# A change to a kernel

A Trainium2 kernel in raw Bass. Each change is traced through the code before it is run; then its result is given, and at the end why.

## The inputs

The reference program's inputs, by name, type and shape:

~~~text
x: float32 [8, 512, 256]
ctx_1024: float32 [8, 1024, 256]
mask_1x1xSxS2_bk1: bool [1, 1, 512, 1024]
L0_xattn_w_q: float32 [256, 1024]
L0_xattn_w_k: float32 [256, 1024]
L0_xattn_w_v: float32 [256, 1024]
L0_xattn_w_o: float32 [1024, 256]
L0_ffn_kernel: float32 [256, 256]
L0_ffn_bias: float32 [256]
L0_ffn_a: float32 [256, 16]
L0_ffn_b: float32 [16, 256]
~~~

## The kernel

This version passes the check below. Parts that the changes do not touch are left out, as marked.

~~~python
import concourse.bass as bass
from concourse import mybir
from contextlib import ExitStack
fp32 = mybir.dt.float32
fp16 = mybir.dt.float16
i32 = mybir.dt.int32
u8 = mybir.dt.uint8
ALU = mybir.AluOpType
ACT = mybir.ActivationFunctionType
AX = mybir.AxisListType
P = 128
EPS = 1e-5
# ... lines 13 to 17 left out
REST = WINDOW - P
GROUP = P // REST
WS = 64.0
def xattn_ffn(nc, x, ctx_in, mask, w_q, w_k, w_v, w_o, kern, bias, lora_a, lora_b, out):
    B, S, D = x.shape
    K = ctx_in.shape[1]
    HD = w_q.shape[1]
    DH = 64
    H = HD // DH
    R = lora_a.shape[1]
    ST, KT, DT, HT = S // P, K // P, D // P, HD // P
    NG = H // GROUP
# ... lines 30 to 32 left out
    xt_v = x.rearrange("b (t p) d -> (b t) p d", p=P)
    out_v = out.rearrange("b (t p) d -> b t p d", p=P)
    outt_v = out.rearrange("b (t p) d -> (b t) p d", p=P)
# ... lines 36 to 39 left out
    with es:
        def sb(name, shape, dt=fp32):
            return es.enter_context(nc.sbuf_tensor(name, shape, dt))
        def sem(name):
            return es.enter_context(nc.semaphore(name))
        ident = sb("ident", [P, P])
# ... lines 46 to 143 left out
        pT_hi = [f.take([GROUP + 1, P], fp16) for _ in range(2)]
        pT_lo = [f.take([GROUP + 1, P], fp16) for _ in range(2)]
        neg_max = f.take([2, GROUP])
        inv_sum = [f.take([GROUP]) for _ in range(2)]
        attn = [f.take([HD]) for _ in range(2)]
        oT_hi = f.take([HT, P], fp16)
        oT_lo = f.take([HT, P], fp16)
        x1 = f.take([D])
        x1b = f.take([D])
        x2 = f.take([D])
# ... lines 154 to 156 left out
        x_res, y = spare[:, 0:2], spare[:, 2:4]
# ... lines 158 to 162 left out
        t_mv = f.take([2])
        t_var = f.take([1])
        t_rstd = f.take([1])
        MIXED, FIRST, END, START, T0, T1, T2, SLOT, HEAD = 0, 1, 2, 3, 4, 5, 6, 8, 10
        KEEP, REST_KEEP = 11, 12
        ps_a = es.enter_context(nc.psum_tensor("ps_a", [P, 2, 1024], fp32))
        gp_s = ps_a
        ps_b = [es.enter_context(nc.psum_tensor(f"ps_b{i}", [P, 512], fp32)) for i in range(4)]
        gp_t = ps_b[0:2]
# ... lines 172 to 179 stand in the diff
        ffn_loaded = sem("ffn_loaded")
        mask_loaded = sem("mask_loaded")
        mask_cast = sem("mask_cast")
        counted = sem("counted")
# ... lines 184 to 230 left out
        item_hi = sem("item_hi")
        item_done = sem("item_done")
        k_moved = sem("k_moved")
        q_moved = [sem(f"q_moved{i}") for i in range(NG)]
# ... lines 235 to 237 left out
        turned = sem("turned")
        pT_hi_made = sem("pT_hi_made")
        pT_lo_made = sem("pT_lo_made")
        pv_made = sem("pv_made")
        attn_made = sem("attn_made")
        res_loaded = [sem(f"res_loaded{i}") for i in range(2)]
        t_var_made = sem("t_var_made")
        t_rstd_made = sem("t_rstd_made")
        x1b_made = sem("x1b_made")
        x2_made = sem("x2_made")
        out_made = sem("out_made")
        out_stored = [sem(f"out_stored{i}") for i in range(2)]
# ... lines 250 to 268 left out
        def item_evacuation(eng, kind, i, j, src, copy, scale_copy):
# ... lines 270 to 273 left out
            if kind == "q":
                return scale_copy(g_qT[:, i, :], src[:, :])
            if kind == "k":
                return copy(g_kT[:, i, j * 512:(j + 1) * 512], src[:, :])
# ... lines 278 to 332 stand in the diff
                return self.per_pair(PAIR_HI, items_before(self.k)[1] + i + more)
        def all_slots(eng, run):
            for k in range(LOOP_AT):
                run(Slot(k))
# ... lines 337 to 350 stand in the diff
                             (w_q, w_k, w_v, w_o)[i].rearrange("(t p) n -> p t n", p=P)).then_inc(raw_loaded[i], 16)
                if n == 0:
                    sp.dma_start(x_in, x_v[0]).then_inc(x_loaded, 16)
            def move_keys(s, done):
                sp.wait_ge(item_done, done)
                dst = f_k[1 - s.par].rearrange("p (m e) i k -> p m e (i k)", e=2)
                src = k_pair.rearrange("p m i k -> p m (i k)")
                for half in range(2):
                    for e in range(2):
                        sp.dma_start(dst[half * DH:(half + 1) * DH, :, e, :],
                                     src[e * DH:(e + 1) * DH, :, :]).then_inc(k_moved, 16)
            def move_queries(s, done, grp):
                sp.wait_ge(item_done, done)
                dst = f_q[1 - s.par].rearrange("p (m e) q -> p m e q", e=2)
                m = slice(GROUP // 2 * grp, GROUP // 2 * (grp + 1))
                for e in range(2):
                    own, other = slice(e * DH, (e + 1) * DH), slice((1 - e) * DH, (2 - e) * DH)
                    sp.dma_start(dst[own, m, e, :], q_pair_hi[own, m, :]).then_inc(q_moved[grp], 16)
                    sp.dma_start(dst[other, m, e, :], q_pair_lo[own, m, :]).then_inc(q_moved[grp], 16)
            s = Start()
            sp.wait_ge(gathered, 16 * 2 * B)
            sp.dma_start(c_in, c_all[:, 0]).then_inc(c_loaded, 16)
            sp.wait_ge(xn_made, ST)
# ... lines 374 to 400 stand in the diff
        def fast_pool(pool):
            for b in range(B):
                for j in range(2):
# ... lines 404 to 406 left out
            def norm(n):
                pool.wait_ge(ln_var_made, n)
                nc.gpsimd.tensor_tensor(ln_rstd, ln_var, neg_half[:, :], ALU.pow).then_inc(ln_rstd_made, 1)
# ... lines 410 to 420 stand in the diff
            for n, i in enumerate((1, 2, 0, 3)):
                act.wait_ge(raw_loaded[i], 16)
                nc.scalar.activation(w_hi[i], raw_w[i], ACT.Copy, scale=WS).then_inc(split_hi, 1)
            nc.scalar.activation(f_ffn_hi, ffn_w[:, :, :], ACT.Copy).then_inc(split_hi, 1)
            def item(s, i, name):
# ... lines 426 to 432 stand in the diff
                    ins = nc.scalar.activation(cT_hi[:, :, 0, P:WINDOW], src[:, :, 1, 0:P:GROUP], ACT.Copy)
# ... lines 434 to 440 stand in the diff
                        k_pair[:, a:z, 0, :],
                        bank[:, 0:(z - a) * WINDOW].rearrange("p (m k) -> p m k", m=z - a), ACT.Copy)
                elif kind == "v":
                    n = H // 2
                    ins = nc.scalar.activation(v_hi[par][:, n * j:n * (j + 1), 0:DH],
                                               bank[:, :].rearrange("p (h d) -> p h d", h=n), ACT.Copy,
                                               scale=span[:, KEEP:KEEP + 1])
                elif kind == "r":
                    src = bank[:, :].rearrange("p (g e d) -> p g e d", e=GROUP, d=DH)
                    for e in range(GROUP):
                        ins = nc.scalar.activation(vr_hi[par][:, 2 * j:2 * j + 2, e, 0:DH], src[:, :, e, :],
                                                   ACT.Copy, scale=span[:, REST_KEEP + e:REST_KEEP + e + 1])
                else:
                    if j % 2 == 0 and s.k >= 0:
                        act.wait_ge(q_moved[j // 2], s.batches(64, 64))
                    ins = nc.scalar.activation(q_pair_hi[:, j, :], bank[:, :], ACT.Copy)
                ins.then_inc(item_hi, 1)
            def exps(s):
                act.wait_ge(max_made, s.slots(1, 2))
                for h in range(GROUP):
                    ins = nc.scalar.activation(probs[(s.k + 1) % 2][:, :, h],
                                               p_scores[:, h // 2, h % 2 * WINDOW:(h % 2 + 1) * WINDOW], ACT.Exp,
                                               bias=neg_max[:, 1, h:h + 1], scale=F_EXP)
# ... lines 464 to 470 stand in the diff
                    m = slice(HT // 2 * int(name[1]), HT // 2 * (int(name[1]) + 1))
                    ins = nc.scalar.activation(oT_hi[:, m, :].rearrange("p t q -> p (t q)"), bank[:, :], ACT.Copy)
                ins.then_inc(item_hi, 1)
            s = Start()
            for i, name in enumerate(ALL_PROJ):
# ... lines 476 to 483 stand in the diff
                                         p_trans[:, 0:(GROUP + 1) * P], ACT.Copy).then_inc(pT_hi_made, 1)
# ... lines 485 to 494 stand in the diff
            def link(s, ins):
                links[0] += 1
                ins.then_inc(f_chain, 1)
                dve.wait_ge(f_chain, s.per_pair(PAIR_LINKS, links[0]))
            PAIR_LINKS = 2 * (NS * 2 + 2 * ST + 2)
# ... lines 500 to 506 stand in the diff
                nc.vector.tensor_scalar(v_hi[par][:, :, DH], ones_h[:, 0:H], span[:, KEEP:KEEP + 1], None, ALU.mult)
                for e in range(GROUP):
                    ins = nc.vector.tensor_scalar(vr_hi[par][:, :, e, DH], ones_h[:, 0:NG],
                                                  span[:, REST_KEEP + e:REST_KEEP + e + 1], None, ALU.mult)
            ins.then_inc(keep_made, 1)
            def norm_stats(s, t, n):
                dve.wait_ge(x_loaded, n)
                ins = nc.vector.bn_stats(ln_stats[:, t, :], x_in[:, t, :])
                if t == ST - 1:
                    link(s, ins)
            def norm_var(s):
# ... lines 518 to 521 left out
                nc.vector.tensor_scalar(ln_var, ln_mv[:, :, 1], EPS, None, ALU.add).then_inc(ln_var_made, 1)
            def norm_apply(t, n):
                dve.wait_ge(ln_rstd_made, n)
                nc.vector.tensor_scalar(xn[:, t, :], x_in[:, t, :], ln_mv[:, t, 0:1], ln_rstd[:, t:t + 1],
                                        ALU.subtract, ALU.mult).then_inc(xn_made, 1)
            def split_weight(n, i):
                dve.wait_ge(split_hi, n + 1)
                nc.vector.scalar_tensor_tensor(out=w_lo[i], in0=raw_w[i], scalar=WS, in1=w_hi[i], op0=ALU.mult,
                                               op1=ALU.subtract).then_inc(split_lo, 1)
            def item(s, i, name):
# ... lines 532 to 538 stand in the diff
                    ins = nc.vector.tensor_tensor(cT_lo[:, :, 0, P:WINDOW], src[:, :, 1, 0:P:GROUP],
                                                  cT_hi[:, :, 0, P:WINDOW], ALU.subtract)
# ... lines 541 to 547 stand in the diff
                        k_pair[:, a:z, 0, :], ALU.subtract)
                elif kind == "v":
                    n = H // 2
                    ins = nc.vector.scalar_tensor_tensor(
                        out=v_lo[par][:, n * j:n * (j + 1), 0:DH], in0=bank[:, :].rearrange("p (h d) -> p h d", h=n),
                        scalar=span[:, KEEP:KEEP + 1], in1=v_hi[par][:, n * j:n * (j + 1), 0:DH], op0=ALU.mult,
                        op1=ALU.subtract)
                elif kind == "r":
                    src = bank[:, :].rearrange("p (g e d) -> p g e d", e=GROUP, d=DH)
                    for e in range(GROUP):
                        ins = nc.vector.scalar_tensor_tensor(
                            out=vr_lo[par][:, 2 * j:2 * j + 2, e, 0:DH], in0=src[:, :, e, :],
                            scalar=span[:, REST_KEEP + e:REST_KEEP + e + 1],
                            in1=vr_hi[par][:, 2 * j:2 * j + 2, e, 0:DH], op0=ALU.mult, op1=ALU.subtract)
                else:
                    ins = nc.vector.tensor_tensor(q_pair_lo[:, j, :], bank[:, :], q_pair_hi[:, j, :], ALU.subtract)
                ins.then_inc(item_done, 1)
            def maxima(s):
                dve.wait_ge(scored, s.slots(1, 2))
# ... lines 567 to 579 left out
            for i, name in enumerate(ALL_PROJ):
                item(start, i, name)
                if i == 2:
                    split_weight(3, 3)
                    dve.wait_ge(split_hi, 5)
                    nc.vector.tensor_tensor(f_ffn_lo, ffn_w[:, :, :], f_ffn_hi, ALU.subtract).then_inc(split_lo, 1)
                    for t in range(ST):
                        norm_stats(start, t, 32)
                if i == 3:
                    norm_var(start)
                if i == 5:
# ... lines 591 to 601 stand in the diff
                    m = slice(HT // 2 * int(name[1]), HT // 2 * (int(name[1]) + 1))
                    nc.vector.tensor_tensor(oT_lo[:, m, :].rearrange("p t q -> p (t q)"), bank[:, :],
                                            oT_hi[:, m, :].rearrange("p t q -> p (t q)"), ALU.subtract) \
                        .then_inc(item_done, 1)
                elif name == "n":
                    nc.vector.tensor_tensor(x2T_lo.rearrange("p t q -> p (t q)"), bank[:, 0:D],
                                            x2T_hi.rearrange("p t q -> p (t q)"), ALU.subtract).then_inc(item_done, 1)
                elif name == "w":
                    dve.wait_ge(res_loaded[tile % 2], s.per_pair(16 * ST, 16 * (tile // 2 + 1)))
                    nc.vector.scalar_tensor_tensor(out=x1, in0=bank[:, 0:D], scalar=1.0 / (WS * WS),
                                                   in1=x_res[:, tile % 2], op0=ALU.mult, op1=ALU.add) \
                        .then_inc(item_done, 1)
                    dve.wait_ge(item_done, s.item(i, 1))
                    link(s, nc.vector.bn_stats(t_stats, x1))
                    nc.vector.memset(wait_slot[:, :], 0.0)
# ... lines 617 to 662 stand in the diff
                    loop_links.append(links[0])
                if s.k == LOOP_END:
                    assert links[0] - loop_links[0] == PAIR_LINKS, (links[0] - loop_links[0], PAIR_LINKS)
                    links[0] += PAIR_LINKS * ((LOOP_END - LOOP_AT) // (2 * NS) - 1)
                slot(s)
            all_slots(dve, counted_slot)
        def fast_pe(pe):
            def wt(i, half):
                return (w_hi, w_lo)[half][i].rearrange("p (t n) -> p t n", t=HT if i == 3 else DT)
            def halves(dst, terms, first=True, last=True):
                n = 3 * len(terms)
                for j, (a_hi, a_lo, b_hi, b_lo) in enumerate(terms):
                    for i, (a, c) in enumerate(((a_hi, b_hi), (a_hi, b_lo), (a_lo, b_hi))):
                        at = 3 * j + i
# ... lines 677 to 685 stand in the diff
                if kind == "c":
                    pe.wait_ge(c_loaded, s.batches(16, 32))
                    for d in range(DT):
                        for part in range(2):
                            mm = nc.tensor.transpose(bank[:, (2 * d + part) * P:(2 * d + part + 1) * P],
                                                     c_in[:, part, d * P:(d + 1) * P], ident[:, :])
                elif kind == "x":
                    pe.wait_ge(xn_made, s.batches(ST, 2 * ST))
# ... lines 694 to 700 stand in the diff
                                    [(wt(1, 0)[:, d, cols], wt(1, 1)[:, d, cols], cT_hi[:, d, 0, :],
                                      cT_lo[:, d, 0, :]) for d in range(DT)])
                elif kind == "q":
                    cols = slice(j * P, (j + 1) * P)
                    mm = halves(bank[:, :], [(wt(0, 0)[:, d, cols], wt(0, 1)[:, d, cols], xT_hi[:, d, :],
                                              xT_lo[:, d, :]) for d in range(DT)])
                else:
                    part = 0 if kind == "v" else 1
                    cols = slice(j * 512, (j + 1) * 512)
                    mm = halves(bank[:, :], [(cT_hi[:, d, part, 0:P], cT_lo[:, d, part, 0:P], wt(2, 0)[:, d, cols],
                                              wt(2, 1)[:, d, cols]) for d in range(DT)])
                mm.then_inc(item_made, 1)
            def scores(s):
                k = s.k + 1
                par, t, grp = k // NS % 2, k % NS // NG, k % NG
                if t == 0:
                    pe.wait_ge(q_moved[grp], s.per_pair(128, 64 * (k // NS + 1)))
                    if grp == 0:
                        pe.wait_ge(k_moved, s.per_pair(128, 64 * (k // NS + 1)))
# ... lines 720 to 728 left out
            for i, name in enumerate(ALL_PROJ):
                if name in ("k0", "v0", "q0"):
                    pe.wait_ge(split_lo, {"k0": 1, "v0": 2, "q0": 3}[name])
                item(start, i, name)
# ... lines 733 to 752 stand in the diff
                    pe.wait_ge(item_done, s.item(0))
                    mm = halves(bank[:, 0:D], [(x2T_hi[:, d, :], x2T_lo[:, d, :], f_ffn_hi[:, d, :],
# ... lines 755 to 762 stand in the diff
                    scores(s)
                if s.k < LAST:
                    if s.k >= 1:
                        pe.wait_ge(pT_lo_made, s.slots(1, 0))
                    pr = probs[s.k % 2]
                    for h in range(GROUP):
                        nc.tensor.transpose(p_trans[:, h * P:(h + 1) * P], pr[:, 0:P, h], ident[:, :])
                    nc.tensor.transpose(p_trans[:, GROUP * P:(GROUP + 1) * P],
# ... lines 771 to 786 stand in the diff
                    for e in range(GROUP):
                        h = grp * GROUP + e
                        mm = halves(dst[:, e * cols:(e + 1) * cols],
# ... lines 790 to 800 stand in the diff
            with sp.Fori(0, B) as b:
                sp.wait_ge(y_made, b * ST + 1)
                sp.dma_start(g_x[:, :, :], x_v[b]).then_inc(gx_loaded, 16)
                sp.dma_start(g_c[:, :, :], ctx_v[b]).then_inc(gc_loaded, 16)
                for t in range(ST):
                    sp.wait_ge(y_made, b * ST + (t + 2))
                    sp.dma_start(out_v[b, t], g_y[:, t % 2, :]).then_inc(y_stored[t % 2], 16)
            for i in range(2):
                sp.wait_ge(y_stored[i], 16 * (B * ST // 2 + 1))
        def general_pool(pool):
            nc.gpsimd.memset(g_v[:, :, :, DH:DH + 1], 1.0).then_inc(g_ones, 1)
            with pool.Fori(0, B) as b:
                pool.wait_ge(g_var, b * (ST + 1) + 1)
                nc.gpsimd.tensor_tensor(rstd[:, :], var_eps[:, :], neg_half[:, :], ALU.pow).then_inc(g_rstd, 1)
                for t in range(ST):
# ... lines 816 to 819 left out
                    nc.gpsimd.tensor_tensor(g_x1b[:, :], g_x1[:, :], bias_all[:, :], ALU.add).then_inc(g_x1b_made, 1)
        def general_act(act):
            act.sem_inc(y_stored[0], 16)
            act.sem_inc(y_stored[1], 16)
# ... lines 824 to 838 left out
        def general_dve(dve):
# ... lines 840 to 842 left out
            nc.vector.tensor_scalar(g_mask, g_mask, MASKED, None, ALU.mult).then_inc(g_setup, 1)
# ... lines 844 to 846 left out
            nc.vector.tensor_scalar(g_nan, g_nan, MASKED, 0.0, ALU.mult, ALU.mult).then_inc(g_setup, 1)
            dve.wait_ge(g_setup, 4)
            LINKS = ST + 1 + NU + ST * 2
            with dve.Fori(0, B) as b:
                chain[0] = 0
                base = b * LINKS
                def link(ins, apart=False):
                    chain[0] += 1
                    ins.then_inc(g_dve, 1)
                    dve.wait_ge(g_dve, base + chain[0])
                    if apart:
                        nc.vector.memset(wait_slot[:, :], 0.0)
# ... lines 859 to 865 left out
                nc.vector.tensor_scalar(var_eps[:, :], mean_var[:, :, 1], EPS, None, ALU.add).then_inc(g_var, 1)
                dve.wait_ge(g_rstd, b * (ST + 1) + 1)
                for t in range(ST):
                    nc.vector.tensor_scalar(g_xn[:, t, :], g_x[:, t, :], mean_var[:, t, 0:1], rstd[:, t:t + 1],
                                            ALU.subtract, ALU.mult).then_inc(g_xn_made, 1)
# ... lines 871 to 876 left out
                def mask_scores(u):
# ... lines 878 to 884 left out
                    nc.vector.tensor_scalar(g_max[:, 1:2], g_max[:, 0:1], -1.0, None, ALU.mult).then_inc(g_masked, 1)
                def norm_heads(u):
# ... lines 887 to 889 left out
                    nc.vector.reciprocal(g_inv[:, :], gp_o[:, DH:DH + 1]).then_inc(g_inv_made, 1)
                    dve.wait_ge(g_inv_made, b * NU + (u + 1))
                    nc.vector.tensor_scalar(g_o[:, h * DH:(h + 1) * DH], gp_o[:, 0:DH], g_inv[:, :],
                                            g_nan[:, u // H:u // H + 1], ALU.mult, ALU.add).then_inc(g_o_made, 1)
                mask_scores(0)
                for u in range(NU):
# ... lines 896 to 901 left out
                    if u % H == H - 1:
# ... lines 903 to 917 left out
                        nc.vector.tensor_scalar(g_x2[:, :], g_x1[:, :], mean_var[:, 0, 0:1], rstd[:, 0:1],
                                                ALU.subtract, ALU.mult).then_inc(g_x2_made, 1)
# ... lines 920 to 928 left out
        def general_pe(pe):
            pe.wait_ge(w_loaded, 64)
            pe.wait_ge(g_ones, 1)
            pe.sem_inc(g_item_dve, 1)
            pe.sem_inc(g_item_act, 1)
            pe.sem_inc(g_probs, 1)
            pe.sem_inc(g_masked, 1)
            pe.sem_inc(y_made, 1)
            pe.sem_inc(g_probsT, 1)
            pe.sem_inc(g_o_made, 1)
            with pe.Fori(0, B) as b:
                for n, (kind, i, j) in enumerate(ITEMS):
                    dst = gp_t[n % 2]
# ... lines 942 to 970 left out
                def scores(u):
                    t, h = u // H, u % H
                    lo = DH * (h % 2)
# ... lines 974 to 1032 left out
        def _(sp):
            sp.dma_start(mask_u8[:, :, :], mask_v).then_inc(mask_loaded, 16)
            path(sp, fast_sp, general_sp)
        @block.gpsimd
        def _(pool):
            nc.gpsimd.memset(ident[:, :], 0.0).then_inc(ident_made, 1)
# ... lines 1039 to 1055 left out
        def _(act):
# ... lines 1057 to 1065 left out
        def _(dve):
            steps = [0]
            def link(ins):
                steps[0] += 1
                ins.then_inc(setup_dve, 1)
                dve.wait_ge(setup_dve, steps[0])
# ... lines 1072 to 1132 left out
            dve.sem_inc(setup_done, 1)
            path(dve, fast_dve, general_dve)
        @block.tensor
        def _(pe):
# ... lines 1137 to 1177 left out
~~~

## The check

Each version is built for the chip and then run in the instruction-level simulator with its race detector on. The run must end, and the outputs must be finite and agree with the reference within bounds. A version can fail by a data race, a semaphore race, a deadlock, NaN or inf, wrong values, a read of memory that it has not written, or a refusal by the build. The simulator fills memory that was never written with NaN and refuses most reads of bytes that still belong to an earlier tile. The race detector takes semaphore waits and drains, with what follows from them, as order. Queue order serves between TensorE's matmuls and transposes, except in the row-tile case below; on another engine it does not order a compute instruction's write after an earlier compute instruction's read, whatever the distance. It also counts as data races, when nothing orders them, two engines on one PSUM bank and 32-partition quadrant, reads included; two matmuls from different row tiles of one tiling mode into one bank and quadrant; and two Pool instructions in which different Q7 cores both read or both write the same 16 partitions, the cores being counted from each operand's start partition. A wait on an engine's compute instruction covers its earlier compute instructions. Most reads of SBUF or PSUM bytes last written under another tensor's name are refused, padding included.

## Change 1, to the kernel above

~~~diff
--- before.py
+++ after.py
@@ -172,8 +172,8 @@
         gp_o, gp_w = ps_b[2], ps_b[3]
         p_scores = ps_a[:, 0, :].rearrange("p (i n) -> p i n", i=2)
         p_trans = ps_a[:, 1, :]
-        p_out = ps_b[0:2]
-        p_item = ps_b[2:4]
+        p_out = ps_b[0]
+        p_item = ps_b[1:4]
         ident_made = sem("ident_made")
         consts_made = sem("consts_made")
         w_loaded = sem("w_loaded")
@@ -278,55 +278,51 @@
             n = 512 // DH
             return copy(g_v[:, i, j * n:(j + 1) * n, 0:DH], src[:, :].rearrange("p (h d) -> p h d", h=n))
         NS = ST * NG
-        PROJ = [["c", "x0"], ["x1", "k0"], ["k1", "k2"], ["v0"], ["v1"], ["r0"], ["r1"]] + \
-               [[f"q{m}"] for m in range(HT)] + [[]] * (NS - 7 - HT)
-        EARLY = [[], ["o1"], [], []]
-        LATE = [["o0"], ["w"], ["n"], ["f"]]
-        K_TILES = [(0, 3), (3, 6), (6, 8)]
+        NT = B * ST
+        LAST = B * NS
+        SLOTS = LAST + 2 * NG - 1
+        LANES = 3
+        PROJ = [["c"], ["x0"], ["x1"], ["k0", "k1", "k2"],
+                ["k3"], ["v0"], [], ["v1", "r0"],
+                ["r1"], ["q0"], [], ["q1", "q2"],
+                ["q3"], ["q4"], ["q5"], ["q6", "q7"]]
+        LATE = [[("n", 2), ("o0", 1)], [("f", 2), ("o1", 1)], [("w", 1)], []]
+        K_TILES = 2
         ALL_PROJ = [i for slot in PROJ for i in slot]
-        TAIL_HI = ("o0", "o1", "n")
-        N_PROJ = len(ALL_PROJ)
-        LAST = B * NS
-        LOOP_AT, LOOP_END = NG, NG + 2 * NS * ((B - 2) // 2)
-        def batch_items(u, proj, tail):
-            n = hi = 0
-            for v in range(u):
-                if proj:
-                    n, hi = n + len(PROJ[v]), hi + len(PROJ[v])
-                if tail:
-                    n += len(EARLY[v % NG] + LATE[v % NG])
-                    hi += sum(i in TAIL_HI for i in EARLY[v % NG] + LATE[v % NG])
+        SPLIT = ("o0", "o1", "n")
+        LOOP_AT, LOOP_END = 2 * NG, 2 * NG + 2 * NS * ((B - 2) // 2)
+        def slot_items(k):
+            proj = PROJ[k % NS] if k < LAST - NS else []
+            late = [(name, k // NG - back) for name, back in LATE[k % NG] if 0 <= k // NG - back < NT]
+            return proj, late
+        def items_before(k):
+            n = hi = len(ALL_PROJ)
+            for j in range(k):
+                proj, late = slot_items(j)
+                n, hi = n + len(proj) + len(late), hi + len(proj) + sum(name in SPLIT for name, _ in late)
             return n, hi
-        def items_before(k):
-            def add(a, b):
-                return a[0] + b[0], a[1] + b[1]
-            if k < NG:
-                return add((N_PROJ, N_PROJ), batch_items(k, True, False))
-            first = add((N_PROJ, N_PROJ), batch_items(NG, True, False))
-            first = (first[0] - batch_items(NG, True, True)[0], first[1] - batch_items(NG, True, True)[1])
-            full = batch_items(NS, True, True)
-            whole = min(k // NS, B - 1)
-            first = (first[0] + whole * full[0], first[1] + whole * full[1])
-            return add(first, batch_items(k - whole * NS, whole < B - 1, True))
-        PAIR_ITEMS = 2 * batch_items(NS, True, True)[0]
-        PAIR_HI = 2 * batch_items(NS, True, True)[1]
+        PAIR_ITEMS, PAIR_HI = [items_before(LOOP_AT + 2 * NS)[i] - items_before(LOOP_AT)[i] for i in range(2)]
+        assert all(sum(map(len, slot_items(k))) <= LANES for k in range(SLOTS))
+        assert PAIR_ITEMS % LANES == 0
         class Slot:
             def __init__(self, k, turn=None):
                 self.k, self.turn = k, turn
                 self.u, self.batch, self.par = k % NS, k // NS, k // NS % 2
                 self.t, self.g = self.u // NG, self.u % NG
-                self.proj = PROJ[self.u] if k < LAST - NS else []
-                self.early, self.late = (EARLY[self.g], LATE[self.g]) if k >= NG else ([], [])
-                self.ahead = len(self.early)
+                self.proj, self.late = slot_items(k)
                 self.norm_ahead = k < LAST - 2 * NS
+            def before(self):
+                return Slot(self.k - 1, self.turn)
+            def bank(self, i):
+                return (items_before(self.k)[0] + i) % LANES
             def per_pair(self, n, first):
                 return first if self.turn is None else self.turn * n + first
             def slots(self, each, more=0):
                 return self.per_pair(2 * NS * each, self.k * each + more)
             def batches(self, each, more):
                 return self.per_pair(2 * each, self.batch * each + more)
-            def tiles(self, each, more):
-                return self.per_pair(2 * ST * each, (self.k // NG - 1) * each + more)
+            def tiles(self, tile, each, more):
+                return self.per_pair(2 * ST * each, tile * each + more)
             def item(self, i, more=0):
                 return self.per_pair(PAIR_ITEMS, items_before(self.k)[0] + i + more)
             def hi_item(self, i, more=0):
@@ -337,14 +333,16 @@
             with eng.Fori(0, (LOOP_END - LOOP_AT) // (2 * NS)) as turn:
                 for k in range(LOOP_AT, LOOP_AT + 2 * NS):
                     run(Slot(k, turn))
-            for k in range(LOOP_END, LAST + NG):
+            for k in range(LOOP_END, SLOTS):
                 run(Slot(k))
         class Start(Slot):
             def __init__(self):
-                self.k, self.turn, self.batch, self.par, self.proj, self.ahead = -1, None, -1, 1, ALL_PROJ, 0
+                self.k, self.turn, self.batch, self.par, self.proj = -1, None, -1, 1, ALL_PROJ
             def item(self, i, more=0):
                 return i + more
             hi_item = item
+            def bank(self, i):
+                return i % LANES
         def fast_sp(sp):
             for n, i in enumerate((1, 2, 0, 3)):
                 sp.dma_start(raw_w[i].rearrange("p (t n) -> p t n", t=HT if i == 3 else DT),
@@ -374,27 +372,27 @@
             sp.dma_start(x_in, x_v[1]).then_inc(x_loaded, 16)
             sp.wait_ge(item_made, 1)
             sp.dma_start(c_in, c_all[:, 1]).then_inc(c_loaded, 16)
-            move_keys(s, ALL_PROJ.index("k2") + 1)
+            move_keys(s, ALL_PROJ.index("k3") + 1)
             for grp in range(NG):
                 move_queries(s, ALL_PROJ.index(f"q{GROUP // 2 * (grp + 1) - 1}") + 1, grp)
             def slot(s):
-                if "k2" in s.proj:
-                    move_keys(s, s.item(s.ahead + 2))
-                if s.u == NG and s.norm_ahead:
+                if "k3" in s.proj:
+                    move_keys(s, s.item(len(s.proj)))
+                if s.u == 8 and s.norm_ahead:
                     sp.wait_ge(xn_made, s.batches(ST, 2 * ST))
                     sp.dma_start(x_in, x_v[s.per_pair(2, s.batch + 2)]).then_inc(x_loaded, 16)
                     sp.dma_start(c_in, c_all[:, s.per_pair(2, s.batch + 2)]).then_inc(c_loaded, 16)
-                if s.proj and s.proj[0] in [f"q{GROUP // 2 * (grp + 1) - 1}" for grp in range(NG)]:
-                    move_queries(s, s.item(s.ahead + 1), int(s.proj[0][1:]) // (GROUP // 2))
+                for grp in range(NG):
+                    if f"q{GROUP // 2 * (grp + 1) - 1}" in s.proj:
+                        move_queries(s, s.item(len(s.proj)), grp)
+                tile = s.k // NG
                 if s.g == 2 and s.k < LAST:
-                    if s.k >= LOOP_AT:
-                        sp.wait_ge(t_var_made, s.tiles(1, 1))
-                    sp.dma_start(x_res[:, s.k // NG % 2], xt_v[s.per_pair(2 * ST, s.k // NG)]) \
-                        .then_inc(res_loaded[s.k // NG % 2], 16)
-                if "f" in s.late:
-                    sp.wait_ge(out_made, s.tiles(1, 1))
-                    sp.dma_start(outt_v[s.per_pair(2 * ST, s.k // NG - 1)], y[:, (s.k // NG - 1) % 2]) \
-                        .then_inc(out_stored[(s.k // NG - 1) % 2], 16)
+                    if tile >= 2:
+                        sp.wait_ge(t_var_made, s.tiles(tile, 1, -1))
+                    sp.dma_start(x_res[:, tile % 2], xt_v[s.tiles(tile, 1, 0)]).then_inc(res_loaded[tile % 2], 16)
+                if s.g == 2 and tile >= 2:
+                    sp.wait_ge(out_made, s.tiles(tile, 1, -1))
+                    sp.dma_start(outt_v[s.tiles(tile, 1, -2)], y[:, tile % 2]).then_inc(out_stored[tile % 2], 16)
             all_slots(sp, slot)
             for i in range(2):
                 sp.wait_ge(out_stored[i], 16 * (B * ST // 2 + 1))
@@ -410,11 +408,12 @@
             norm(1)
             norm(2)
             def slot(s):
-                if "w" in s.late:
-                    pool.wait_ge(t_var_made, s.tiles(1, 2))
+                if s.g == 3 and NG <= s.k < LAST + NG:
+                    tile = s.k // NG - 1
+                    pool.wait_ge(t_var_made, s.tiles(tile, 1, 1))
                     nc.gpsimd.tensor_tensor(t_rstd, t_var, neg_half[:, 0:1], ALU.pow).then_inc(t_rstd_made, 1)
                     nc.gpsimd.tensor_tensor(x1b, x1, bias_all[:, :], ALU.add).then_inc(x1b_made, 1)
-                if s.u == 10 and s.norm_ahead:
+                if s.u == 11 and s.norm_ahead:
                     norm(s.batches(1, 3))
             all_slots(pool, slot)
         def fast_act(act):
@@ -426,7 +425,7 @@
                 par = 1 - s.par
                 kind, j = name[0], int(name[1:] or 0)
                 act.wait_ge(item_made, s.item(i, 1))
-                bank = p_item[made_parity(s, i)]
+                bank = p_item[s.bank(i)]
                 if kind == "c":
                     src = bank[:, :].rearrange("p (d t k) -> p d t k", d=DT, t=2)
                     nc.scalar.activation(cT_hi[:, :, :, 0:P], src, ACT.Copy)
@@ -434,7 +433,7 @@
                 elif kind == "x":
                     ins = nc.scalar.activation(xT_hi[:, j, :], bank[:, :], ACT.Copy)
                 elif kind == "k":
-                    a, z = K_TILES[j]
+                    a, z = K_TILES * j, K_TILES * (j + 1)
                     if j == 0 and s.k >= 0:
                         act.wait_ge(k_moved, s.batches(64, 64))
                     ins = nc.scalar.activation(
@@ -464,7 +463,7 @@
                 ins.then_inc(exp_made, 1)
             def tail_item(s, i, name):
                 act.wait_ge(item_made, s.item(i, 1))
-                bank = p_item[made_parity(s, i)]
+                bank = p_item[s.bank(i)]
                 if name == "n":
                     ins = nc.scalar.activation(x2T_hi.rearrange("p t q -> p (t q)"), bank[:, 0:D], ACT.Copy)
                 else:
@@ -476,8 +475,6 @@
                 item(s, i, name)
             exps(s)
             def slot(s):
-                for i, name in enumerate(s.early):
-                    tail_item(s, i, name)
                 if s.k < LAST:
                     act.wait_ge(turned, s.slots(1, 1))
                     nc.scalar.activation(pT_hi[s.k % 2].rearrange("p h q -> p (h q)"),
@@ -485,10 +482,10 @@
                 if s.k < LAST - 1:
                     exps(s)
                 for i, name in enumerate(s.proj):
-                    item(s, s.ahead + i, name)
-                for i, name in enumerate(s.late):
-                    if name in TAIL_HI:
-                        tail_item(s, s.ahead + len(s.proj) + i, name)
+                    item(s, i, name)
+                for i, (name, _) in enumerate(s.late):
+                    if name in SPLIT:
+                        tail_item(s, len(s.proj) + i, name)
             all_slots(act, slot)
         def fast_dve(dve):
             links = [0]
@@ -500,7 +497,6 @@
             start = Start()
             dve.sem_inc(out_stored[0], 16)
             dve.sem_inc(out_stored[1], 16)
-            dve.sem_inc(t_var_made, 1)
             for par in range(2):
                 nc.vector.memset(v_lo[par][:, :, DH], 0.0)
                 nc.vector.memset(vr_lo[par][:, :, :, DH], 0.0)
@@ -532,7 +528,7 @@
                 par = 1 - s.par
                 kind, j = name[0], int(name[1:] or 0)
                 dve.wait_ge(item_hi, s.hi_item(i, 1))
-                bank = p_item[made_parity(s, i)]
+                bank = p_item[s.bank(i)]
                 if kind == "c":
                     src = bank[:, :].rearrange("p (d t k) -> p d t k", d=DT, t=2)
                     nc.vector.tensor_tensor(cT_lo[:, :, :, 0:P], src, cT_hi[:, :, :, 0:P], ALU.subtract)
@@ -541,7 +537,7 @@
                 elif kind == "x":
                     ins = nc.vector.tensor_tensor(xT_lo[:, j, :], bank[:, :], xT_hi[:, j, :], ALU.subtract)
                 elif kind == "k":
-                    a, z = K_TILES[j]
+                    a, z = K_TILES * j, K_TILES * (j + 1)
                     ins = nc.vector.tensor_tensor(
                         k_pair[:, a:z, 1, :],
                         bank[:, 0:(z - a) * WINDOW].rearrange("p (m k) -> p m k", m=z - a),
@@ -591,11 +587,11 @@
                     for t in range(ST):
                         norm_apply(t, 2)
             maxima(start)
-            def tail_item(s, i, name):
-                tile = s.k // NG - 1
-                bank = p_item[made_parity(s, i)]
-                if name in TAIL_HI:
-                    dve.wait_ge(item_hi, s.hi_item(i, 1))
+            def tail_item(s, i, name, tile):
+                bank = p_item[s.bank(i)]
+                if name in SPLIT:
+                    split_before = sum(other in SPLIT for other, _ in s.late[:i - len(s.proj)])
+                    dve.wait_ge(item_hi, s.hi_item(len(s.proj) + split_before, 1))
                 else:
                     dve.wait_ge(item_made, s.item(i, 1))
                 if name[0] == "o":
@@ -617,46 +613,48 @@
                     link(s, nc.vector.bn_aggr(t_mv, t_stats))
                     nc.vector.tensor_scalar(t_var, t_mv[:, 1:2], EPS, None, ALU.add).then_inc(t_var_made, 1)
                 else:
-                    dve.wait_ge(x1b_made, s.tiles(1, 1))
+                    dve.wait_ge(x1b_made, s.tiles(tile, 1, 1))
                     dve.wait_ge(out_stored[tile % 2], s.per_pair(16 * ST, 16 * (tile // 2 + 1)))
                     nc.vector.tensor_tensor(y[:, tile % 2], bank[:, 0:D], x1b, ALU.add).then_inc(out_made, 1)
-                    dve.wait_ge(out_made, s.tiles(1, 1))
+                    dve.wait_ge(out_made, s.tiles(tile, 1, 1))
                     dve.sem_inc(item_done, 1)
             def slot(s):
-                for i, name in enumerate(s.early):
-                    tail_item(s, i, name)
+                if 2 <= s.k <= LAST + 1:
+                    k = s.k - 2
+                    out_bank = p_out[:, 0:GROUP * (DH + 1)].rearrange("p (h d) -> p h d", h=GROUP)
+                    dve.wait_ge(pv_made, s.slots(1, -1))
+                    link(s, nc.vector.reciprocal(inv_sum[k % 2], out_bank[:, :, DH]))
+                    nc.vector.tensor_tensor(
+                        attn[k // NG % 2][:, k % NG * GROUP * DH:(k % NG + 1) * GROUP * DH]
+                        .rearrange("p (h d) -> p h d", h=GROUP),
+                        out_bank[:, :, 0:DH], inv_sum[k % 2].unsqueeze(2).broadcast_to([P, GROUP, DH]), ALU.mult) \
+                        .then_inc(attn_made, 1)
                 if s.k < LAST - 1:
                     maxima(s)
+                if s.k >= 1:
+                    b = s.before()
+                    for i, name in enumerate(b.proj):
+                        item(b, i, name)
+                    for i, (name, tile) in enumerate(b.late):
+                        tail_item(b, len(b.proj) + i, name, tile)
+                for name, tile in s.late:
+                    if name == "n":
+                        dve.wait_ge(t_rstd_made, s.tiles(tile, 1, 1))
+                        nc.vector.tensor_scalar(x2, x1, t_mv[:, 0:1], t_rstd, ALU.subtract, ALU.mult) \
+                            .then_inc(x2_made, 1)
                 if s.k < LAST:
                     dve.wait_ge(pT_hi_made, s.slots(1, 1))
                     nc.vector.tensor_tensor(pT_lo[s.k % 2].rearrange("p h q -> p (h q)"),
                                             p_trans[:, 0:(GROUP + 1) * P],
                                             pT_hi[s.k % 2].rearrange("p h q -> p (h q)"), ALU.subtract) \
                         .then_inc(pT_lo_made, 1)
-                if "n" in s.late:
-                    dve.wait_ge(t_rstd_made, s.tiles(1, 1))
-                    nc.vector.tensor_scalar(x2, x1, t_mv[:, 0:1], t_rstd, ALU.subtract, ALU.mult) \
-                        .then_inc(x2_made, 1)
-                for i, name in enumerate(s.proj):
-                    item(s, s.ahead + i, name)
-                if 1 <= s.k <= LAST:
-                    k = s.k - 1
-                    out_bank = p_out[k % 2][:, 0:GROUP * (DH + 1)].rearrange("p (h d) -> p h d", h=GROUP)
-                    dve.wait_ge(pv_made, s.slots(1, 0))
-                    link(s, nc.vector.reciprocal(inv_sum[k % 2], out_bank[:, :, DH]))
-                    nc.vector.tensor_tensor(
-                        attn[k // NG % 2][:, k % NG * GROUP * DH:(k % NG + 1) * GROUP * DH]
-                        .rearrange("p (h d) -> p h d", h=GROUP),
-                        out_bank[:, :, 0:DH], inv_sum[k % 2].unsqueeze(2).broadcast_to([P, GROUP, DH]), ALU.mult) \
-                        .then_inc(attn_made, 1)
-                for i, name in enumerate(s.late):
-                    tail_item(s, s.ahead + len(s.proj) + i, name)
-                if s.norm_ahead and s.u in range(6, 6 + ST):
-                    norm_stats(s, s.u - 6, s.batches(16, 16 * 3))
-                if s.norm_ahead and s.u == 10:
+                if s.norm_ahead and s.u in (9, 10):
+                    for t in range(ST // 2 * (s.u - 9), ST // 2 * (s.u - 8)):
+                        norm_stats(s, t, s.batches(16, 16 * 3))
+                if s.norm_ahead and s.u == 11:
                     norm_var(s)
-                if s.norm_ahead and s.u in range(12, 12 + ST):
-                    norm_apply(s.u - 12, s.batches(1, 3))
+                if s.norm_ahead and s.u >= NS - ST:
+                    norm_apply(s.u - (NS - ST), s.batches(1, 3))
             loop_links = []
             def counted_slot(s):
                 if s.k == LOOP_AT:
@@ -677,9 +675,9 @@
                         mm = nc.tensor.matmul(dst, a, c, start=(first and at == 0), stop=(last and at == n - 1))
                 return mm
             def claim(s, i):
-                if s.k >= 0 or i >= 2:
-                    pe.wait_ge(item_done, s.item(i, -1))
-                return p_item[made_parity(s, i)]
+                if s.k >= 0 or i >= LANES:
+                    pe.wait_ge(item_done, s.item(i, 1 - LANES))
+                return p_item[s.bank(i)]
             def item(s, i, name):
                 kind, j = name[0], int(name[1:] or 0)
                 bank = claim(s, i)
@@ -694,7 +692,7 @@
                     for t in range(ST):
                         mm = nc.tensor.transpose(bank[:, t * P:(t + 1) * P], xn[:, t, j * P:(j + 1) * P], ident[:, :])
                 elif kind == "k":
-                    a, z = K_TILES[j]
+                    a, z = K_TILES * j, K_TILES * (j + 1)
                     for m in range(a, z):
                         cols = slice(m * P, (m + 1) * P)
                         mm = halves(bank[:, (m - a) * WINDOW:(m - a + 1) * WINDOW],
@@ -733,20 +731,20 @@
             pe.wait_ge(keep_made, 1)
             pe.wait_ge(split_lo, 5)
             scores(start)
-            def tail_item(s, i, name):
+            def tail_item(s, i, name, tile):
                 bank = claim(s, i)
                 if name[0] == "o":
                     pe.wait_ge(attn_made, s.slots(1, -2 if name == "o0" else -1))
                     for m in range(HT // 2):
                         c = int(name[1]) * HT // 2 + m
                         mm = nc.tensor.transpose(bank[:, m * P:(m + 1) * P],
-                                                 attn[(s.k // NG - 1) % 2][:, c * P:(c + 1) * P], ident[:, :])
+                                                 attn[tile % 2][:, c * P:(c + 1) * P], ident[:, :])
                 elif name == "w":
-                    pe.wait_ge(item_done, s.item(1))
+                    pe.wait_ge(item_done, s.item(0))
                     mm = halves(bank[:, 0:D], [(oT_hi[:, m, :], oT_lo[:, m, :], wt(3, 0)[:, m, :],
                                                 wt(3, 1)[:, m, :]) for m in range(HT)])
                 elif name == "n":
-                    pe.wait_ge(x2_made, s.tiles(1, 1))
+                    pe.wait_ge(x2_made, s.tiles(tile, 1, 1))
                     for d in range(DT):
                         mm = nc.tensor.transpose(bank[:, d * P:(d + 1) * P], x2[:, d * P:(d + 1) * P], ident[:, :])
                 else:
@@ -755,8 +753,6 @@
                                                 f_ffn_lo[:, d, :]) for d in range(DT)])
                 mm.then_inc(item_made, 1)
             def slot(s):
-                for i, name in enumerate(s.early):
-                    tail_item(s, i, name)
                 if s.k < LAST:
                     pe.wait_ge(exp_made, s.slots(1, 1))
                 if s.k < LAST - 1:
@@ -771,16 +767,16 @@
                                         pr[:, P:WINDOW, :].rearrange("p k e -> p (k e)"), ident[:, :]) \
                         .then_inc(turned, 1)
                 for i, name in enumerate(s.proj):
-                    item(s, s.ahead + i, name)
+                    item(s, i, name)
                 if 1 <= s.k <= LAST:
                     k = s.k - 1
                     par, grp = k // NS % 2, k % NG
-                    hi, lo, dst = pT_hi[k % 2], pT_lo[k % 2], p_out[k % 2]
+                    hi, lo, dst = pT_hi[k % 2], pT_lo[k % 2], p_out
                     cols = DH + 1
                     if s.k == LAST:
                         pe.wait_ge(pT_lo_made, LAST)
-                    if s.k >= 3:
-                        pe.wait_ge(attn_made, s.slots(1, -2))
+                    if s.k >= 2:
+                        pe.wait_ge(attn_made, s.slots(1, -1))
                     halves(dst[:, 0:GROUP * cols],
                            [(hi[:, GROUP, :], lo[:, GROUP, :], vr_hi[par][:, grp].rearrange("p e d -> p (e d)"),
                              vr_lo[par][:, grp].rearrange("p e d -> p (e d)"))], last=False)
@@ -790,11 +786,9 @@
                                     [(hi[:, e, :], lo[:, e, :], v_hi[par][:, h, :], v_lo[par][:, h, :])],
                                     first=False, last=(e == GROUP - 1))
                     mm.then_inc(pv_made, 1)
-                for i, name in enumerate(s.late):
-                    tail_item(s, s.ahead + len(s.proj) + i, name)
+                for i, (name, tile) in enumerate(s.late):
+                    tail_item(s, len(s.proj) + i, name, tile)
             all_slots(pe, slot)
-        def made_parity(s, i):
-            return i % 2 if s.k < 0 else (items_before(s.k)[0] + i) % 2
         def general_sp(sp):
             for w, src in ((wq, w_q), (wk, w_k), (wv, w_v), (wo, w_o)):
                 sp.dma_start(w, src.rearrange("(t p) n -> p t n", p=P)).then_inc(w_loaded, 16)
~~~

### Trace

1. Hunks in order.
- Banks: `p_out` goes from `ps_b[0:2]` to `ps_b[0]`; `p_item` from two banks to `ps_b[1:4]`.
- Schedule: new `PROJ`, `LATE` with tile offsets, `K_TILES = 2`, `LOOP_AT = 2*NG`, `SLOTS`, and rewritten counters and `Slot`.
- SP: waits for `k3`, `x_in`/`c_in` reload at `u == 8`, residual loads and output stores at `g == 2`.
- Pool: tail at `g == 3`, norm at `u == 11`.
- ACT: bank choice, no early items.
- DVE: initial `t_var_made` increment gone; items handled one slot late; attention normalised two slots late.
- PE: `claim` looks back three items; PV uses one bank; `made_parity` gone.

2. Sizes. The names `q0..q7` give HT = 8, and the old tiles (0,3),(3,6),(6,8) cover the same 8. `PROJ` has 16 entries. With four groups, NS = 16 and ST = 4. `k_pair[:, a:z]` with a = 2j, j = 0..3 covers 0..8 in smaller pieces than the old three-wide ones, so each still fits its bank. `SLOTS = LAST + 7`, last slot LAST+6.

3. Are the counters periodic? `ALL_PROJ` has 19 items and each batch adds 5·4 = 20 late ones, so `PAIR_ITEMS` = 78, divisible by 3. Slot 8 has r1, n(tile 0), o0(tile 1); slot 40 has the same names with tiles 8 later. Slots 7 and 39 also match, which matters because `before()` at slot 8 of a later turn denotes slot 7 plus a turn. The fullest slots (0, 1, 3, 4, 5, 8, 9, 12, 13) hold three items. Both assertions hold.
   `norm_ahead` is frozen at build time. Does a last turn run norms too far? Loop slots 32..39 have u = 0..7, and the norm actions need u ≥ 8. Closed.

4. Bank reuse. `claim` waits on `s.item(i, 1 - LANES)`. Item n uses bank n%3 and waits for n-2 completions, so item n-3 is finished. Start: item 3 waits for 1, which is c. First slot: c is item 19, bank 1, waiting for 17. ACT reads the bank before `item_hi`, which DVE awaits for the split items; w and f are read by DVE alone. No bank conflict follows.

5. Does the deferred DVE work deadlock against `claim`? At PE slot 3, k0, k1, k2 precede PV. The third claim needs at most all of slot 2's items, which DVE handles in slot 3 after `pv_made >= 2` (PV in PE slot 2) and maxima of the scores PE issues at the start of slot 3. ACT's halves of slot 2 need `turned` 3 and maxima from DVE slot 2. All are already reachable. A slot has at most three items, so no claim reaches into its own slot. No cycle.

6. PV on one bank. PE slot k computes PV k-1 and waits `attn_made >= k-1`; DVE makes that count at the start of its slot k, after `pv_made >= k-1`. k=1: no earlier reader. k=2: PE waits 1, DVE slot 2 normalises index 0. A middle k=20 waits 19. k=LAST waits LAST-1; DVE LAST+1 normalises the last. The `reciprocal` and the multiply both precede `attn_made`, and a wait on an engine's compute instruction covers its earlier compute instructions. The Trainium skill's PSUM page says two engines on one bank and quadrant must be kept apart by semaphores; both directions have one here.

7. Late operands. o0 of tile t is in slot 4t+4 and waits 4t+2 normalisations (groups 0 and 1, its 512 columns). o1, in 4t+5, waits 4t+4. w in 4t+6 waits `item_done >= s.item(0)`, which includes both o items. f in 4t+9 does the same for n in 4t+8. Are `oT` and `x2T` rewritten while read? ACT's next write follows a later PE `item_made`, which covers the old matmuls.

8. Hi counts. Slot 9 is q0, f, o1. For o1 the slice `s.late[:1]` holds only f, so `split_before` is 0 and DVE waits one hi item after q0's. Slot 8: n counts 0, o0 counts 1 after r1. Both match ACT's order. Item increments also run in order: the bare `dve.sem_inc(item_done, 1)` for f follows a wait on `out_made`, which covers earlier DVE instructions.

9. Tail chain for tile 0: w is computed in PE slot 6 and finished by DVE in slot 7. Pool slot 7 waits `t_var_made >= 1`, with the offset increment removed consistently. DVE slot 8 waits `t_rstd_made >= 1` and writes `x2`; PE n waits `x2_made >= 1`. DVE handles n in 9 and f in 10.
   `x1` is next rewritten in slot 11. Earlier readers are DVE's `bn_stats`, covered by its own link's wait, Pool (`x1b_made` awaited by f) and DVE's `x2`, covered by f's own wait on `out_made`; `t_mv` is covered too. Pool rewrites `x1b` after `t_var_made >= 2`, which follows f's read.

10. SP. The residual of tile 2 waits `t_var_made >= 1`, so `x_res[0]` was read by w of tile 0. At slot 10 the store of tile 0 waits `out_made >= 1`, made in DVE slot 10; DVE does not need a later SP slot to get there. The last store is at LAST+6 for tile NT-1, whose f is PE slot LAST+5 and DVE LAST+6. The final totals therefore arrive. Each parity semaphore has one outstanding DMA, since the next is gated by the previous consumer.

11. Does reloading `c_in` at u = 8 race with PE's c? The printed wait there is on `xn_made`, which says nothing of c. The same SP queue waited for k3's `item_done` at u = 4, and c precedes it. Closed by that.

12. Keys and queries. k3 ends in slot 4 and scores need the keys at slot 15. q1 (slot 11), q3 (12), q5 (14), q7 (15) serve scores issued at slots 15, 16, 17, 18. SP slot 15 waits on DVE slot 16, before PE 18. Each move still adds 64, and ACT's reuse waits are unchanged.

13. Projection operands. In batch 0, c is item 19 and k0 is 22; k0's claim waits 20, so c is done. `cT` is rewritten only after r1. `xn` is rewritten at u 12..15, after x1's item. `x_in` goes in at 8, stats at 9 and 10 and variance and Pool at 11, with waits between. Links per batch: one reciprocal per slot replaces the old one, while the tail pairs and norm pair keep their number, so `PAIR_LINKS` still matches.

14. Left out: the PSUM use in setup before `path`, and the bodies of maxima and scores. Bank use in setup cannot be checked.

15. No fault was found. The riskiest access is PV writing the single `p_out` bank, closed by `pe.wait_ge(attn_made, s.slots(1, -1))`. The next is item banks read a slot late, closed by `claim`. The forecast is a pass.

Verdict before the run: it passes the check (chance of passing: 85 in 100).

### Result

The version passed the check.

## Why change 1 passed

A near version failed with a data race:

~~~text
PsumBankConflict: PSUM bank conflict (core 0): PE WRITE(ps_a) and the earlier Activation READ(ps_a) both use PSUM bank 3, partitions 0-31, and nothing orders them: the earlier instruction is Activation instruction #50 and engine PE is only synchronized with Activation instructions through #48.
Prior Instruction I-730 : ACT Activation wait:S[turned]>=2 out=[dt.float16@arena_set+82944:[[95232, 128], [1, 640]]] in=[dt.float32@ps_a_set+1024:[[2048, 128], [1, 640]], 0, 1, 0] func=ActivationFunctionType.Copy  update:S[pT_hi_made]++1
[cut]
~~~

From that version to this one (the hunks that bear on the fault; 3 others are left out):

~~~diff
--- before.py
+++ after.py
@@ -173,5 +173,5 @@
         p_scores = ps_a[:, 0, :].rearrange("p (i n) -> p i n", i=2)
         p_trans = ps_a[:, 1, :]
-        p_out = [ps_a[:, 1, (GROUP + 1) * P:1024], ps_b[0]]
+        p_out = ps_b[0]
         p_item = ps_b[1:4]
         ident_made = sem("ident_made")
@@ -619,9 +620,7 @@
                     dve.sem_inc(item_done, 1)
             def slot(s):
-                if s.k < LAST - 1:
-                    maxima(s)
                 if 2 <= s.k <= LAST + 1:
                     k = s.k - 2
-                    out_bank = p_out[k % 2][:, 0:GROUP * (DH + 1)].rearrange("p (h d) -> p h d", h=GROUP)
+                    out_bank = p_out[:, 0:GROUP * (DH + 1)].rearrange("p (h d) -> p h d", h=GROUP)
                     dve.wait_ge(pv_made, s.slots(1, -1))
                     link(s, nc.vector.reciprocal(inv_sum[k % 2], out_bank[:, :, DH]))
@@ -771,10 +772,10 @@
                     k = s.k - 1
                     par, grp = k // NS % 2, k % NG
-                    hi, lo, dst = pT_hi[k % 2], pT_lo[k % 2], p_out[k % 2]
+                    hi, lo, dst = pT_hi[k % 2], pT_lo[k % 2], p_out
                     cols = DH + 1
                     if s.k == LAST:
                         pe.wait_ge(pT_lo_made, LAST)
-                    if s.k >= 3:
-                        pe.wait_ge(attn_made, s.slots(1, -2))
+                    if s.k >= 2:
+                        pe.wait_ge(attn_made, s.slots(1, -1))
                     halves(dst[:, 0:GROUP * cols],
                            [(hi[:, GROUP, :], lo[:, GROUP, :], vr_hi[par][:, grp].rearrange("p e d -> p (e d)"),
~~~

The riskiest place is the `P·V` output. `p_out = ps_b[0]` is 512 fp32, one bank of its own, and holds GROUP * (DH + 1) = 260 columns. `pe.wait_ge(attn_made, s.slots(1, -1))` orders its reuse: PE slot 2 waits for 1, slot 20 for 19. DVE's `reciprocal` and multiply both precede that increment, and DVE's read waits on `pv_made`.

The near version put `p_out[0]` at `ps_a[:, 1, (GROUP + 1) * P:1024]`. `ps_a` spans 2048 fp32, four banks. `p_trans[:, 0:640]` covers elements 1024 to 1663, so it fills bank 2 and the first 128 columns of bank 3. `p_out[0]`, elements 1664 to 2047, lies in bank 3 too.

The message names ACT's copy waiting on `turned` >= 2, reading those 640 columns. The PE write is cut off in the message; likely it is PV 0 in slot 1, which waits for no `pT_hi_made` of that slot. Transposes into `p_trans` do wait, on `pT_lo_made`. Disjoint columns do not help: the rule, in the message and on the Trainium skill's PSUM page, is by bank and quadrant. The original kernel kept both outputs in `ps_b[0:2]`, away from `p_trans`.

On a chip. No chip run of this version is shown, and a pass in the simulator leaves that open.

The trace in hindsight. Step 6 decided it: one `p_out` bank, with a semaphore in each direction. Steps 4 and 5 close the item banks: item 19 takes bank 1 and waits for 17 completions. The 19 projection items, 78 items per pair, the slot list, the `split_before` cases and the last store at LAST+6 all recount as written. Step 14 left the setup's PSUM use and the bodies of maxima and scores open; the pass settles them for the simulator only.

To carry over. When a PSUM output is moved, work out which 2 KiB banks it and its neighbours cover, since two engines on disjoint columns of one bank and quadrant still collide when nothing orders them. When two output banks become one, check that the writer waits for the previous result's last reader.
